# A change to a kernel

A Trainium2 kernel in raw Bass. Each change is traced through the code before it is run; then its result is given, and at the end why.

## The inputs

From the reference program:

~~~python
kernel_name = 'mk_seq_postln_d1_jaxref_r8_557d6e'
~~~

The reference program's inputs, by name, type and shape:

~~~text
L0_attn_x: float32 [8, 512, 128]
L0_attn_Wq: float32 [128, 128]
L0_attn_Wk: float32 [128, 64]
L0_attn_Wv: float32 [128, 64]
L0_attn_Wo: float32 [128, 128]
L0_attn_lambda_q1: float32 [4]
L0_attn_lambda_k1: float32 [4]
L0_attn_lambda_q2: float32 [4]
L0_attn_lambda_k2: float32 [4]
L0_attn_rms_w: float32 [8]
L0_ffn_router_w: float32 [128, 8]
L0_ffn_router_b: float32 [8]
L0_ffn_w1: float32 [8, 128, 1024]
L0_ffn_w2: float32 [8, 512, 128]
~~~

## The kernel

This version passes the check below. Parts that the changes do not touch are left out, as marked.

~~~python
import math
from contextlib import ExitStack
import numpy as np
import concourse.bass as bass
from concourse import mybir
F32 = mybir.dt.float32
BF16 = mybir.dt.bfloat16
U32 = mybir.dt.uint32
I32 = mybir.dt.int32
ALU = mybir.AluOpType
ACT = mybir.ActivationFunctionType
AX = mybir.AxisListType
B, T, E = 8, 512, 128
P = 128
H, KVH = 16, 8
HD = E // H // 2
NI = T // P
NX = 8
FFN = 512
NF = FFN // P
LAMBDA_INIT = 0.8 - 0.6 * math.exp(-0.3 * 12)
RMS_EPS, LN_EPS = 1e-6, 1e-5
MASKED = -1e30
BIG = 3e38
Q_PART = [0, 0, 0, 1, 1, 2]
K_PART = [0, 1, 2, 0, 1, 0]
TERMS = len(Q_PART)
L = 64
NB = T // L
MROW = 2 * TERMS * HD
VW = 2 * HD + 1
SUPER = KVH // 2
NS = B * SUPER
CH = [0, 8, 1, 7, 2, 6, 3, 5, 4]
NC = len(CH)
NU = 2 * NC
PHASES = NS + 12
LAG = 2
STEPS = [(0, 1), (2, 3), (3, 2), (4, 5), (5, 4), (6, 7), (7, 6), (8, 8)]
PV_AT = {3: [0], 5: [1], 6: [2], 7: [3], 8: [4]}
PV_TAIL_AT = {0: [5], 1: [6, 7]}
NPV = len(STEPS)
NEWTON = 15
SLOT = 256
NSLOT = B * T // SLOT + NX - 1
NTILE = B * T // P
RING = 4
XW = E + 2
PAIR_USES = [(2, "turn_max", 1), (4, "turn_ot", 3)]
BATCH_USES = [(6, "q", -4), (8, "q_swap", -4), (6, "k", -3), (8, "k_swap", -3), (2, "v", -1),
              (6, "turn_attn", 10), (8, "wo", 10), (6, "turn_x1", 11), (8, "router", 11)]
FOR_DVE = ("q", "q_swap", "k", "k_swap", "wo", "router")
def uses(g, t):
    found = []
    for slot, name, lag in PAIR_USES:
        if slot == t and 0 <= g - lag < NS:
            found.append((name, g - lag))
    for slot, name, lag in BATCH_USES:
        b = (g - lag) // SUPER
        if slot == t and (g - lag) % SUPER == 0 and (1 if lag < 0 else 0) <= b < B:
            found.append((name, b))
    return found
# ... lines 63 to 86 left out
NAT_NO, ST_NO, NAT_OUT, ST_OUT = rings()
NAT_RING, ST_RING = 2, 3
def build(nc, xT, x, wq, wv, wo, lam, rms, router_w, router_b, w12, c_rope, c_ident, c_mask, c_tri, c_iota,
          c_spare, c_pad, out):
    with ExitStack() as ctx:
        def sb(name, shape, dt=F32):
            return ctx.enter_context(nc.sbuf_tensor(name, shape, dt))
        def bank(name, width=512):
            return ctx.enter_context(nc.psum_tensor(name, [P, width], F32))
        def two_banks(name):
            return ctx.enter_context(nc.psum_tensor(name, [P, 2, 512], F32))
        def sem(name):
            return ctx.enter_context(nc.semaphore(name))
        qk_parts = nc.dram_tensor("qk_parts", (B, 2, TERMS, 2, 2, HD, KVH, T), BF16).ap()
        qk_apart = nc.dram_tensor("qk_apart", (B, 2, TERMS, 2, 2, HD, KVH, 2 * T), BF16).ap()
        max_rows = nc.dram_tensor("max_rows", (NS, 2, 2, NB, 3, 2, L), BF16).ap()
        x_sorted = nc.dram_tensor("x_sorted", (NSLOT * SLOT, XW), F32).ap()
# ... lines 104 to 132 left out
        qd = sb("qd", [P, KVH, T], BF16)
        kd = sb("kd", [P, KVH, T], BF16)
        qz = sb("qz", [P, KVH, NB, 2, L], BF16)
        kz = sb("kz", [P, KVH, NB, 2, L], BF16)
# ... lines 137 to 165 left out
        logit = sb("logit", [P, NTILE, NX])
        old = kz[:, :, :, :, :].rearrange("p k n j l -> p (k n j l)").bitcast(F32)
        RT, XS = NTILE * NX, RING * SLOT // P * XW
        rt = {n: old[:, RT * i:RT * i + RT].rearrange("p (n e) -> p n e", e=NX)
# ... lines 170 to 181 left out
        WB, SA = RING * 3 * FFN, NF * SLOT
# ... lines 183 to 213 left out
        s_split = [sem("s_split_q"), sem("s_split_k")]
        s_written = [sem("s_written_q"), sem("s_written_k")]
        s_apart = [sem("s_apart_q"), sem("s_apart_k")]
        s_stored = [sem("s_stored_q"), sem("s_stored_k")]
        s_vaug = sem("s_vaug")
        s_qz = [sem(f"s_qz{i}") for i in range(SUPER)]
        s_kz = [sem(f"s_kz{i}") for i in range(SUPER)]
        s_nat = sem("s_nat")
        s_nfree = sem("s_nfree")
        s_mt = sem("s_mt")
        s_msp = sem("s_msp")
        s_mw = sem("s_mw")
        s_mrow = [sem(f"s_mrow{i}") for i in range(SUPER)]
        s_st = sem("s_st")
        s_sfree = sem("s_sfree")
        s_pv = sem("s_pv")
# ... lines 230 to 256 left out
        LN_STEPS = 8
        STEADY = NSLOT // RING
        def slots(eng, body):
            for j in range(2 * RING):
                body(j, j // RING, j % RING)
            with eng.Fori(2, STEADY) as k:
                for n in range(RING):
                    body(RING * k + n, k, n)
            for n in range(NSLOT - RING * STEADY):
                body(RING * STEADY + n, STEADY, n)
        def wait(eng, s, n):
            if not isinstance(n, int) or n > 0:
                eng.wait_ge(s, n)
        def nat_wait(eng, no):
            if no >= NAT_RING:
                eng.wait_ge(s_nfree, NAT_OUT[no - NAT_RING])
        def st_wait(eng, no):
            if no >= ST_RING:
                eng.wait_ge(s_sfree, ST_OUT[no - ST_RING])
        def batch_of(g, lag):
            b = (g - lag) // SUPER
            return b if (g - lag) % SUPER == 0 and 0 <= b < B else None
        consts = [(ident[:, :], c_ident), (ident_b[:, :], c_mask[:, 0:P]), (wo_s[:, :], wo),
                  (tri[:, :, :], c_tri), (iota[:, :], c_iota),
                  (lam_s[:, :, :].rearrange("p a d -> p (a d)"), lam.partition_broadcast(P)),
                  (rw_s[:, :], router_w), (rms_s[:, :], rms), (rb_s[:, :], router_b.partition_broadcast(P))]
        ALL_CONST = 16 * len(consts)
        def write_parts(eng, bn, a):
            wait(eng, s_split[a], 5 * bn + 5)
            for term, part in enumerate((Q_PART, K_PART)[a]):
                eng.dma_start(qk_parts[bn, a, term].rearrange("j r d k t -> (j r d k) t"),
                              parts[:, a, part, :]).then_inc(s_written[a], 16)
        def write_apart(eng, bn, a):
            wait(eng, s_apart[a], 2 * bn + 2)
            for term, part in enumerate((Q_PART, K_PART)[a]):
                eng.dma_start(qk_apart[bn, a, term].rearrange("j r d k t -> (j r d k) t"),
                              apart[:, a, part, :, :, :].rearrange("p n j l -> p (n j l)"))\
                    .then_inc(s_stored[a], 16)
        def load_dense(eng, dst, bn, a, q, done):
            for r in range(2):
                eng.dma_start(dst[L * r:L * r + MROW, 2 * q:2 * q + 2, :].rearrange("p k t -> p (k t)"),
                              qk_parts[bn, a, :, :, r, :, 2 * q:2 * q + 2, :]
                              .rearrange("m j d k t -> (m j) d (k t)")).then_inc(done, 16)
        def load_apart(eng, dst, bn, a, q, r, done):
            eng.dma_start(dst[L * r:L * r + MROW, 2 * q:2 * q + 2, :, :, :].rearrange("p k n j l -> p (k n j l)"),
                          qk_apart[bn, a, :, :, r, :, 2 * q:2 * q + 2, :]
                          .rearrange("m j d k t -> (m j) d (k t)")).then_inc(done, 16)
        STORED = 16 * TERMS
        LOADED = 16 * 4
        spare = [(dst[L * r + MROW:L * r + L], n) for dst, n in ((qz[:, :, :, :, :].rearrange("p k n j l -> p (k n j l)"), 0),
                                                                 (kd[:, :, :].rearrange("p k t -> p (k t)"), 0),
                                                                 (kz[:, :, :, :, :].rearrange("p k n j l -> p (k n j l)"), 1),
                                                                 (qd[:, :, :].rearrange("p k t -> p (k t)"), 0))
                 for r in range(2)]
        @block.sync
        def _(sp):
            def max_out(s):
                wait(sp, s_sfree, ST_OUT[ST_NO["turn_max", s]])
                sp.dma_start(max_rows[s].rearrange("v r q k j l -> (v r q k) (j l)"), mturn[:, :]).then_inc(s_mw, 16)
            def max_in(s):
                q = s % SUPER
                wait(sp, s_mw, 16 * (s + 1))
                for r in range(2):
                    for v in range(2):
                        sp.dma_start(qd[L * r + MROW:L * r + MROW + 6, 2 * q + v, :]
                                     .rearrange("p (q l) -> p q l", l=L),
                                     max_rows[s, v, r].rearrange("q k j l -> (k j) q l")).then_inc(s_mrow[q], 16)
            sp.dma_start(xt_s[:, :, :, :], xT[:, 0]).then_inc(s_xt, 16)
            sp.dma_start(wq_s[:, :, :], wq).then_inc(s_w, 16)
            sp.dma_start(wv_s[:, :], wv).then_inc(s_w, 16)
            sp.dma_start(ident_h[:, :], c_mask[:, P:2 * P]).then_inc(s_w, 16)
            sp.dma_start(mask_h[:, :], c_mask[:, 2 * P:3 * P]).then_inc(s_w, 16)
            sp.dma_start(turned_h[:, :], c_mask[:, 3 * P:4 * P]).then_inc(s_w, 16)
            for dst, src in consts:
                sp.dma_start(dst, src).then_inc(s_const, 16)
            sp.dma_start(xn[:, :, :], x[0:T, :].rearrange("(i p) d -> p i d", p=P)).then_inc(s_xn, 16)
            write_apart(sp, 0, 0)
            write_parts(sp, 0, 1)
            write_parts(sp, 0, 0)
            write_apart(sp, 0, 1)
            wait(sp, s_stored[0], STORED)
            for r in range(2):
                load_apart(sp, qz, 0, 0, 0, r, s_qz[0])
            wait(sp, s_written[1], STORED)
            load_dense(sp, kd, 0, 1, 0, s_qz[0])
            wait(sp, s_first, 5)
            sp.dma_start(xt_s[:, :, :, :], xT[:, 1]).then_inc(s_xt, 16)
            for g in range(PHASES):
                s = g + 1
                if s < NS:
                    b, q = s // SUPER, s % SUPER
                    if s >= SUPER:
                        wait(sp, s_nat, NAT_NO["max", s - SUPER, NC - 1] + 1)
                    if q == 0:
                        wait(sp, s_stored[0], STORED * (b + 1))
                        wait(sp, s_written[1], STORED * (b + 1))
                    for r in range(2):
                        load_apart(sp, qz, b, 0, q, r, s_qz[q])
                    load_dense(sp, kd, b, 1, q, s_qz[q])
                if g == 0:
                    sp.dma_start(x_sorted, c_pad).then_inc(s_xzero, 16)
                s = g - 1
                if 0 <= s < NS:
                    b, q = s // SUPER, s % SUPER
                    if s >= SUPER:
                        wait(sp, s_st, ST_NO["exp", s - SUPER, NU - 1] + 1)
                    if q == 0:
                        wait(sp, s_written[0], STORED * (b + 1))
                        wait(sp, s_stored[1], STORED * (b + 1))
                    load_dense(sp, qd, b, 0, q, s_kz[q])
                    max_out(s)
                    load_apart(sp, kz, b, 1, q, 0, s_kz[q])
                    max_in(s)
                    load_apart(sp, kz, b, 1, q, 1, s_kz[q])
                for a in range(2):
                    b = batch_of(g, a - 3)
                    if b:
                        write_parts(sp, b, a)
                        write_apart(sp, b, a)
                b = batch_of(g, -1)
                if b and b + 1 < B:
                    wait(sp, s_sfree, ST_OUT[ST_NO["v", b]])
                    sp.dma_start(xt_s[:, :, :, :], xT[:, b + 1]).then_inc(s_xt, 16)
                b = batch_of(g, 11)
                if b is not None and b + 1 < B:
                    wait(sp, s_nfree, NAT_OUT[NAT_NO["wo", b]])
                    sp.dma_start(xn[:, :, :], x[(b + 1) * T:(b + 2) * T, :].rearrange("(i p) d -> p i d", p=P))\
                        .then_inc(s_xn, 16)
            sp.wait_ge(s_scat, 16 * NTILE)
            for j in range(NSLOT):
                wait(sp, s_ln, LN_STEPS * (j - RING) + 3)
                sp.dma_start(xs[:, j % RING, :, :], x_sorted[j * SLOT:(j + 1) * SLOT, :]
                             .rearrange("(a p) d -> p a d", p=P)).then_inc(s_xs[j % RING], 16)
            for par in range(2):
                sp.wait_ge(s_outs[par], 32 * ((NSLOT + 1 - par) // 2))
        @block.tensor
        def _(pe):
            def nat_bank(s, u):
                return nat_b[NAT_NO["max", s, u // 2] % NAT_RING][:, u % 2, :]
            def st_bank(s, u):
                return st_b[ST_NO["exp", s, u] % ST_RING]
            def nat_mask(s, u):
                i, r = CH[u // 2], u % 2
                bk, lo = nat_bank(s, u), L * r
                if 0 < i < NB:
                    pe.matmul(bk[:, :].rearrange("p (n t) -> p n t", t=L)[:, NB - 1 - i:NB:i, :],
                              ident_h[lo:lo + L, :], mask_h[lo:lo + L, :], start=True, stop=True)
                else:
                    pe.matmul(bk[:, T - L:T], ident_h[lo:lo + L, :], mask_h[lo:lo + L, 0:L], start=True, stop=True)
            def nat_a(s, u):
                i, r = CH[u // 2], u % 2
                bk, lo, kv, wa = nat_bank(s, u), L * r, 2 * (s % SUPER), L * (NB - i)
                m = pe.matmul(bk[:, 0:wa], qz[lo:lo + L, kv, NB - 1 - i].rearrange("p j l -> p (j l)"),
                              kd[lo:lo + L, kv, 0:wa], start=False, stop=True, skip_group_check=True)
                if i == 0 and u % 2:
                    m.then_inc(s_nat, 1)
            def nat_b_(s, u):
                i, r = CH[u // 2], u % 2
                bk, lo, kv, wa = nat_bank(s, u), L * r, 2 * (s % SUPER) + 1, L * (NB - i)
                m = pe.matmul(bk[:, wa:T], qz[lo:lo + L, kv, i - 1].rearrange("p j l -> p (j l)"),
                              kd[lo:lo + L, kv, 0:T - wa], start=False, stop=True, skip_group_check=True)
                if u % 2:
                    m.then_inc(s_nat, 1)
            def st_mask(s, u):
                i, r = CH[u // 2], 1 - u % 2
                bk, lo = st_bank(s, u), L * r
                if 0 < i < NB:
                    pe.matmul(bk[:, :].rearrange("p (n t) -> p n t", t=L)[:, 0:NB - i + 1:NB - i, :],
                              ident_h[lo:lo + L, :], turned_h[lo:lo + L, :], start=True, stop=True)
                else:
                    pe.matmul(bk[:, 0:L], ident_h[lo:lo + L, :], turned_h[lo:lo + L, 0:L], start=True, stop=True)
            def st_a(s, u):
                i, r = CH[u // 2], 1 - u % 2
                bk, lo, kv, wa = st_bank(s, u), L * r, 2 * (s % SUPER), L * (NB - i)
                m = pe.matmul(bk[:, 0:wa], kz[lo:lo + L, kv, i].rearrange("p j l -> p (j l)"), qd[lo:lo + L, kv, L * i:T],
                              start=False, stop=True, skip_group_check=True)
                if i == 0:
                    m.then_inc(s_st, 1)
            def st_b_(s, u):
                i, r = CH[u // 2], 1 - u % 2
                bk, lo, kv, wa = st_bank(s, u), L * r, 2 * (s % SUPER) + 1, L * (NB - i)
                pe.matmul(bk[:, wa:T], kz[lo:lo + L, kv, NB - i].rearrange("p j l -> p (j l)"), qd[lo:lo + L, kv, wa:T],
                          start=False, stop=True, skip_group_check=True).then_inc(s_st, 1)
            def scores(g, u):
                i = CH[u // 2]
                has_nat, has_st = g < NS, 0 <= g - LAG < NS
                if has_nat:
                    if u == 0:
                        wait(pe, s_qz[g % SUPER], LOADED * (g // SUPER + 1))
                    if u % 2 == 0:
                        nat_wait(pe, NAT_NO["max", g, u // 2])
                    nat_mask(g, u)
                if has_st:
                    s = g - LAG
                    if u == 0:
                        wait(pe, s_kz[s % SUPER], LOADED * (s // SUPER + 1))
                        wait(pe, s_mrow[s % SUPER], LOADED * (s // SUPER + 1))
                    st_wait(pe, ST_NO["exp", s, u])
                    st_mask(s, u)
                if has_nat and i < NB:
                    nat_a(g, u)
                if has_st and i < NB:
                    st_a(g - LAG, u)
                if has_nat and i:
                    nat_b_(g, u)
                if has_st and i:
                    st_b_(g - LAG, u)
            def pv(s, step):
                kv, vb = 2 * (s % SUPER), (s // SUPER) % 2
                of = STEPS[step]
                wait(pe, s_sfree, ST_OUT[ST_NO["exp", s, 2 * max(of) + 1]])
                if step == 0:
                    wait(pe, s_ot, s)
                    if s % SUPER == 0 and s:
                        wait(pe, s_sfree, ST_OUT[ST_NO["v", s // SUPER]])
                for v in range(2):
                    pos = of[v]
                    kb = CH[pos] if v == 0 else NB - CH[pos]
                    for r in range(2):
                        t = 2 * v + r
                        cols = prob[:, pos, r, 0:T - L * kb] if v == 0 else prob[:, pos, r, L * kb:T]
                        m = pe.matmul(pv_b[32 * t:32 * t + 32, L * kb:T], v_aug[:, vb, kv + v, kb, :], cols,
                                      start=kb == 0, stop=True, skip_group_check=True)
                m.then_inc(s_pv, 1)
            def project(name, bk):
                k = ["q", "q_swap", "k", "k_swap"].index(name)
                return pe.matmul(bk[:, :], wq_s[:, k, :], xt_s[:, :, 0, :], start=True, stop=True)
            def project_v(bk):
                for n in range(NB):
                    m = pe.matmul(bk[:, L * n:L * n + L],
                                  xt_s[:, n, :, :].rearrange("p j l -> p (j l)"), wv_s[:, :], start=True, stop=True)
                return m
            def use(name, n):
                if name in FOR_DVE:
                    no = NAT_NO[name, n]
                    bk, done = nat_b[no % NAT_RING][:, 0, :], s_nat
                    nat_wait(pe, no)
                else:
                    no = ST_NO[name, n]
                    bk, done = st_b[no % ST_RING], s_st
                    st_wait(pe, no)
                if name == "turn_max":
# ... lines 499 to 510 left out
                elif name == "wo":
                    wait(pe, s_sfree, ST_OUT[ST_NO["turn_attn", n]])
                    for i in range(NI):
                        m = pe.matmul(bk[:, i * P:(i + 1) * P], dt_s[:, i * P:(i + 1) * P], wo_n[:, :],
# ... lines 515 to 519 left out
                elif name == "router":
                    wait(pe, s_sfree, ST_OUT[ST_NO["turn_x1", n]])
                    for i in range(NI):
                        m = pe.matmul(bk[:, i * NX:(i + 1) * NX], x1t[:, i * P:(i + 1) * P], rw_s[:, :],
                                      start=True, stop=True)
                elif name == "v":
                    m = project_v(bk)
                else:
                    wait(pe, s_xt, 16 * (n + 1))
                    m = project(name, bk)
# ... lines 530 to 539 left out
            for a in range(2):
                pe.wait_ge(s_turned[a], 2)
            for g in range(PHASES):
                for t in range(NC):
                    for u in (2 * t, 2 * t + 1):
                        scores(g, u)
                    if 0 <= g - LAG < NS:
                        for step in PV_AT.get(t, []):
                            pv(g - LAG, step)
                    if 0 <= g - LAG - 1 < NS:
                        for step in PV_TAIL_AT.get(t, []):
                            pv(g - LAG - 1, step)
# ... lines 552 to 557 left out
            def turn_x(j, k, n):
                wait(pe, s_xs[n], 16 * (k + 1))
                wait(pe, s_xst, j)
                for a in range(SLOT // P):
                    m = pe.transpose(banks[4][:, a * P:(a + 1) * P], xs[:, n, a, 0:E], ident[:, :])
                m.then_inc(s_xturn, 1)
            def hidden(j, k, n):
                wait(pe, s_xst, j + 1)
                wait(pe, s_wg[n], 16 * (k + 1))
                for f in range(NF):
                    wait(pe, s_u, NF * (j - 1) + f + 1)
                    for h in range(2):
                        m = pe.matmul(banks[f][:, h * SLOT:(h + 1) * SLOT],
                                      wbuf[:, n, h * FFN + f * P:h * FFN + (f + 1) * P], xst[:, n % 2, :],
                                      start=h == 0, stop=True, skip_group_check=h == 1)
                    m.then_inc(s_h, 1)
            def down(j, n):
                wait(pe, s_u, NF * (j + 1))
                wait(pe, s_ln, LN_STEPS * (j - 2) + 3)
                for a in range(SLOT // P):
                    for f in range(NF):
                        m = pe.matmul(banks[5 + n % 2][:, a * P:(a + 1) * P],
                                      u_s[:, n % 2, f, a * P:(a + 1) * P],
                                      wbuf[:, n, 2 * FFN + f * P:2 * FFN + (f + 1) * P],
                                      start=f == 0, stop=f == NF - 1)
                m.then_inc(s_y, 1)
            def slot(j, k, n):
                hidden(j, k, n)
                if not isinstance(j, int) or j + 1 < NSLOT:
                    turn_x(j + 1, k + (n + 1) // RING, (n + 1) % RING)
                if not isinstance(j, int) or j >= 1:
                    down(j - 1, (n - 1) % RING)
# ... lines 590 to 594 left out
        def _(act):
            nc.scalar.dma_start(rope[:, :, :], c_rope).then_inc(s_rope, 16)
            for dst, n in spare:
                nc.scalar.dma_start(dst, c_spare[n, :, 0:dst.shape[1]]).then_inc(s_spare, 16)
            def exp(s, u):
                pos, r = u // 2, 1 - u % 2
                no = ST_NO["exp", s, u]
                wait(act, s_st, no + 1)
                if s:
                    step = max(n for n in range(NPV) if pos in STEPS[n])
                    wait(act, s_pv, NPV * (s - 1) + step + 1)
                nc.scalar.activation(prob[:, pos, r, :], st_b[no % ST_RING][:, :], ACT.Exp).then_inc(s_sfree, 1)
            def take_v(src, bn, done):
                for j in range(2):
                    nc.scalar.activation(v_aug[L * j:L * j + L, bn % 2, :, :, VW * j:VW * j + 2 * HD],
                                         src[L * j:L * j + L, :].rearrange("p (n k v) -> p k n v", k=KVH, v=2 * HD),
                                         ACT.Copy).then_inc(done, 1)
            def take(name, n):
                if name in FOR_DVE:
                    return
                no = ST_NO[name, n]
                bk = st_b[no % ST_RING]
                wait(act, s_st, no + 1)
                if name == "v":
                    wait(act, s_pv, NPV * SUPER * (n - 1))
                    take_v(bk, n, s_sfree)
                    return
                if name == "turn_max":
                    wait(act, s_mw, 16 * n)
                    dst, src = mturn[:, :], bk[0:96, 0:P // 2].bitcast(BF16)
                elif name == "turn_ot":
                    q = n % SUPER
                    if q == 0 and n:
                        wait(act, s_post, 4 * (n // SUPER - 1) + 1)
                    dst = on_s[:, :, 2 * q:2 * q + 2, :, :].rearrange("p i k r c -> p i (k r) c")
                    src = bk[:, :].rearrange("p (i t c) -> p i t c", i=NI, t=4)[:, :, :, 0:2 * VW]
                elif name == "turn_attn":
                    dst, src = dt_s[:, :], bk[:, :]
                else:
                    dst, src = x1t[:, :], bk[:, :]
                nc.scalar.activation(dst, src, ACT.Copy).then_inc(s_sfree, 1)
            def take_ot(s):
                wait(act, s_pv, NPV * (s + 1))
                nc.scalar.activation(ot[:, :], pv_b[:, :], ACT.Copy).then_inc(s_ot, 1)
            def part(a, k):
                wait(act, s_split[a], 2 * k + 1)
                nc.scalar.activation(parts[:, a, k, :], (rot, rest)[k][:, a, :], ACT.Copy).then_inc(s_split[a], 1)
# ... lines 642 to 649 left out
            nc.scalar.activation(lam_d[:, 2:4], lam_d[:, 0:2], ACT.Exp).then_inc(s_lexp, 1)
            for g in range(PHASES):
                for t in range(NC):
                    if t == 2 and 0 <= g - LAG - 1 < NS:
                        take_ot(g - LAG - 1)
                    if 0 <= g - LAG < NS:
                        exp(g - LAG, 2 * t)
                        exp(g - LAG, 2 * t + 1)
                    for name, n in uses(g, t):
                        take(name, n)
# ... lines 660 to 662 left out
            def normalise(j, k, n):
                wait(act, s_rs2, 3 * (j + 1))
                wait(act, s_outs[n % 2], 32 * (2 * k + n // 2))
                for a in range(SLOT // P):
                    nc.scalar.activation(ynorm[:, n % 2, a, :], ymix[:, n % 2, a, :], ACT.Identity,
                                         bias=shift2[:, n % 2, a:a + 1],
                                         scale=rstd2[:, n % 2, a:a + 1]).then_inc(s_norm, 1)
            def slot(j, k, n):
                for f in range(NF):
                    wait(act, s_h, NF * j + f + 1)
                    wait(act, s_u, NF * (j - 1) + f + 1)
                    nc.scalar.activation(sa[:, f, :], banks[f][:, 0:SLOT], ACT.Silu).then_inc(s_silu, 1)
                if not isinstance(j, int) or j >= 2:
                    normalise(j - 2, k - (n < 2), (n - 2) % RING)
            slots(act, slot)
# ... lines 678 to 680 left out
        def _(pool):
# ... lines 682 to 687 left out
            def split(bn, a, k):
                if k == 0:
                    wait(pool, s_turned[a], 2 * bn + 2)
                wait(pool, s_split[a], 5 * bn + k)
                if bn and k in (1, 3, 4):
                    wait(pool, s_written[a], STORED * bn)
                    wait(pool, s_apart[a], 2 * bn)
                if k == 0:
# ... lines 696 to 700 left out
                elif k == 3:
                    m = nc.gpsimd.tensor_copy(parts[:, a, 1, :], rest[:, a, :])
                else:
                    m = nc.gpsimd.tensor_tensor(parts[:, a, 2, :], rest[:, a, :], parts[:, a, 1, :], ALU.subtract)
                m.then_inc(s_split[a], 1)
            def split_max(s):
# ... lines 707 to 709 left out
                if s:
                    wait(pool, s_sfree, ST_OUT[ST_NO["turn_max", s - 1]])
                nc.gpsimd.tensor_copy(msplit[:, :, 0], src).then_inc(s_msp, 1)
                wait(pool, s_msp, n + 1)
# ... lines 714 to 719 left out
            NH = NI * KVH * 2
            def over_total(b):
                wait(pool, s_rl, 2 * b + 2)
                wait(pool, s_post, 4 * b)
                nc.gpsimd.tensor_tensor(at[:, :, :],
                                        on_s[:, :, :, :, :].rearrange("p i k r (j v) -> p (i k r j) v", v=VW)
                                        [:, :, 0:2 * HD],
                                        rl[:, :].unsqueeze(2).to_broadcast([P, 2 * NH, 2 * HD]), ALU.mult)\
                    .then_inc(s_post, 1)
            def difference(b):
                wait(pool, s_post, 4 * b + 1)
                pair = at[:, :, :].rearrange("p (n j) v -> p n j v", j=2)
                nc.gpsimd.tensor_tensor(dif[:, :, :], pair[:, :, 0, :], pair[:, :, 1, :], ALU.add).then_inc(s_post, 1)
            def square(b):
                wait(pool, s_post, 4 * b + 2)
                nc.gpsimd.tensor_tensor(sq[:, :, :], dif[:, :, :], dif[:, :, :], ALU.mult).then_inc(s_post, 1)
            def inverse_root(b):
                n = NEWTON * b
                for k in range(3):
                    m = n + 3 + 4 * k
                    wait(pool, s_newton, m)
                    nc.gpsimd.tensor_tensor(ny[:, :], rinv[:, :], rinv[:, :], ALU.mult).then_inc(s_newton, 1)
                    wait(pool, s_newton, m + 1)
                    nc.gpsimd.tensor_tensor(ny[:, :], ny[:, :], nv[:, :], ALU.mult).then_inc(s_newton, 1)
                    wait(pool, s_newton, m + 2)
                    nc.gpsimd.tensor_scalar(ny[:, :], ny[:, :], 1.5, None, ALU.add).then_inc(s_newton, 1)
                    wait(pool, s_newton, m + 3)
                    nc.gpsimd.tensor_tensor(rinv[:, :], rinv[:, :], ny[:, :], ALU.mult).then_inc(s_newton, 1)
            def rms_norm(b):
                wait(pool, s_newton, NEWTON * (b + 1))
                wait(pool, s_post, 4 * b + 3)
                if b:
                    wait(pool, s_sfree, ST_OUT[ST_NO["turn_attn", b - 1]])
                nc.gpsimd.tensor_tensor(dn[:, :, :], dif[:, :, :],
                                        rinv[:, :].unsqueeze(2).to_broadcast([P, NH, 2 * HD]), ALU.mult)\
                    .then_inc(s_post, 1)
            def layer_norm(b):
                wait(pool, s_bn, 8 * b + 8)
                wait(pool, s_rstd, 2 * b)
                wait(pool, s_x1, 4 * b)
                nc.gpsimd.tensor_scalar(vare[:, :], bag[:, :, 1], LN_EPS, None, ALU.add).then_inc(s_rstd, 1)
                wait(pool, s_rstd, 2 * b + 1)
                nc.gpsimd.tensor_tensor(rstd[:, :], vare[:, :], half[:, 0:NI], ALU.pow).then_inc(s_rstd, 1)
                wait(pool, s_rstd, 2 * b + 2)
                for i in range(NI):
                    nc.gpsimd.tensor_scalar(x1_all[:, NI * b + i, 0:E], res[:, i, :], bag[:, i, 0:1], rstd[:, i:i + 1],
                                            ALU.subtract, ALU.mult).then_inc(s_x1, 1)
            pool.wait_ge(s_vzero, 3)
            for k in (0, 2, 4):
                split(0, 1, k)
            for g in range(PHASES):
                for t in range(NC):
                    if t == 0 and 0 <= g - 1 < NS:
                        split_max(g - 1)
                    for a in range(2):
                        b = batch_of(g, a - 3)
                        if b and t < 5:
                            split(b, a, t)
                    b = batch_of(g, 6)
                    if b is not None:
                        if t == 6:
                            over_total(b)
                        if t == 7:
                            difference(b)
                        if t == 8:
                            square(b)
                    b = batch_of(g, 7)
                    if b is not None and t == 2:
                        inverse_root(b)
                    if b is not None and t == 3:
                        rms_norm(b)
                    b = batch_of(g, 11)
                    if b is not None and t == 0:
                        layer_norm(b)
            def weights(j):
                nc.gpsimd.indirect_dma_start(out=wbuf[:, j % RING, :], out_offset=None, in_=w12,
                                             in_offset=bass.IndirectOffsetOnAxis(es_u[:, j:j + 1], 0))\
                    .then_inc(s_wg[j % RING], 16)
            pool.wait_ge(s_x1, NI * B)
            pool.wait_ge(s_xzero, 16)
            pool.wait_ge(s_pos, 1)
            for n in range(NTILE):
                nc.gpsimd.indirect_dma_start(out=x_sorted, out_offset=bass.IndirectOffsetOnAxis(pos_u[:, n:n + 1], 0),
                                             in_=x1_all[:, n, :], in_offset=None).then_inc(s_scat, 16)
                if 1 <= n <= RING:
                    if n == 1:
                        pool.wait_ge(s_pos, 2)
                    weights(n - 1)
            def scatter(j):
                pool.wait_ge(s_norm, 2 * (j + 1))
                for a in range(SLOT // P):
                    nc.gpsimd.indirect_dma_start(out=out,
                                                 out_offset=bass.IndirectOffsetOnAxis(row_u[:, j % RING, a:a + 1], 0),
                                                 in_=ynorm[:, j % 2, a, :], in_offset=None)\
                        .then_inc(s_outs[j % 2], 16)
            for j in range(NSLOT):
                par = j % 2
                pool.wait_ge(s_ln, LN_STEPS * (j + 1))
                wait(pool, s_norm, 2 * (j - 1))
                nc.gpsimd.tensor_tensor(rstd2[:, par], var2[:, par], half[:, 0:2], ALU.pow).then_inc(s_rs2, 1)
                pool.wait_ge(s_rs2, 3 * j + 1)
                for a in range(SLOT // P):
                    nc.gpsimd.tensor_scalar(shift2[:, par, a:a + 1], bag2[:, par, a, 0:1], rstd2[:, par, a:a + 1],
                                            -1.0, ALU.mult, ALU.mult).then_inc(s_rs2, 1)
                if j + RING < NSLOT:
                    weights(j + RING)
                if j:
                    scatter(j - 1)
            scatter(NSLOT - 1)
        @block.vector
        def _(dve):
            V = nc.vector
# ... lines 832 to 834 left out
            def rotate(name, bn, src):
                k = ["q", "q_swap", "k", "k_swap"].index(name)
                wait(dve, s_split[k // 2], 5 * bn - 4)
                return V.tensor_tensor((rot1, rot2)[k % 2][:, k // 2, :], src[:, :], rope[:, k, :], ALU.mult)
            def set_apart(bn, a):
                wait(dve, s_split[a], 5 * bn + 5)
                wait(dve, s_stored[a], STORED * bn)
                for j in range(2):
                    V.tensor_copy(apart[L * j:L * j + L, a, :, :, j, :].rearrange("p k n l -> p (k n) l"),
                                  parts[L * j:L * j + L, a, :, :].rearrange("p k (n l) -> p (k n) l", l=L))\
                        .then_inc(s_apart[a], 1)
# ... lines 846 to 864 left out
            V.tensor_scalar(lam_n[:, :], lam_d[:, 3:4], lam_d[:, 2:3], -LAMBDA_INIT, ALU.subtract, ALU.add)\
                .then_inc(s_lam, 1)
            V.tensor_scalar(rms_c[:, :], rms_s[:, :], (1.0 - LAMBDA_INIT) * math.sqrt(2 * HD), None, ALU.mult)\
                .then_inc(s_lam, 1)
            dve.wait_ge(s_lam, 4)
            V.tensor_scalar(wo_n[:, :], wo_s[:, :], rms_c[:, 0:1], None, ALU.mult).then_inc(s_won, 1)
            def first_guess(b):
                n = NEWTON * b
                wait(dve, s_post, 4 * b + 3)
                wait(dve, s_newton, n)
                V.tensor_reduce(ss[:, :], sq[:, :, :], AX.X, ALU.add).then_inc(s_ss, 1)
                wait(dve, s_ss, 2 * b + 1)
                V.tensor_scalar(ss[:, :], ss[:, :], 2 * HD * RMS_EPS, None, ALU.add).then_inc(s_ss, 1)
                wait(dve, s_ss, 2 * b + 2)
                V.tensor_scalar(nv[:, :], ss[:, :], -0.5, None, ALU.mult).then_inc(s_newton, 1)
                V.tensor_scalar(nint[:, :], ss[:, :].bitcast(I32), 1, None, ALU.logical_shift_right)\
                    .then_inc(s_newton, 1)
                wait(dve, s_newton, n + 2)
                V.tensor_scalar(rinv[:, :].bitcast(I32), nint[:, :], -1.0, float(0x5F3759DF), ALU.mult, ALU.add)\
                    .then_inc(s_newton, 1)
            def row_max(s, t):
                no, i = NAT_NO["max", s, t], CH[t]
                if t == 0:
                    wait(dve, s_mt, 2 * (s - 1))
                wait(dve, s_nat, no + 1)
                V.tensor_reduce(mr[:, s % 2, :, i, i:i + NB],
                                nat_b[no % NAT_RING][:, :, :].rearrange("p r (n t) -> p r n t", t=L), AX.X, ALU.max)\
                    .then_inc(s_nfree, 1)
            def pair_max(s):
                wait(dve, s_nfree, NAT_OUT[NAT_NO["max", s, NC - 1]])
                wait(dve, s_msp, 4 * (s - 2) + 2)
                V.tensor_reduce(mt[:, s % 2, 0, :, ::-1], mr[:, s % 2, :, 0:NB, 0:NB], AX.X, ALU.max).then_inc(s_mt, 1)
                V.tensor_reduce(mt[:, s % 2, 1, :, :], mr[:, s % 2, :, 1:NC, NB:2 * NB], AX.X, ALU.max).then_inc(s_mt, 1)
            def take(name, n):
                if name not in FOR_DVE:
                    return
                no = NAT_NO[name, n]
                bk = nat_b[no % NAT_RING][:, 0, :]
                wait(dve, s_nat, no + 1)
                if name == "wo":
                    wait(dve, s_xn, 16 * (n + 1))
                    wait(dve, s_x1, 4 * n)
                    V.tensor_tensor(res[:, :, :], bk[:, :].rearrange("p (i d) -> p i d", i=NI), xn[:, :, :],
                                    ALU.add).then_inc(s_nfree, 1)
                    wait(dve, s_nfree, NAT_OUT[no])
                    for i in range(NI):
                        V.bn_stats(bst[:, i, :], res[:, i, :]).then_inc(s_bn, 1)
                    wait(dve, s_bn, 8 * n + 4)
                    dve.nop(nofuse=True)
                    for i in range(NI):
                        V.bn_aggr(bag[:, i, :], bst[:, i, :]).then_inc(s_bn, 1)
                elif name == "router":
                    V.tensor_tensor(logit[:, NI * n:NI * n + NI, :],
                                    bk[:, 0:NI * NX].rearrange("p (i e) -> p i e", i=NI),
                                    rb_s[:, :].unsqueeze(1).to_broadcast([P, NI, NX]), ALU.add)\
                        .then_inc(s_nfree, 1)
                else:
                    rotate(name, n, bk).then_inc(s_nfree, 1)
                    a = 0 if name in ("q", "q_swap") else 1
                    if name in ("q_swap", "k_swap"):
                        wait(dve, s_nfree, NAT_OUT[no])
                        dve.nop(nofuse=True).then_inc(s_turned[a], 2)
            wait(dve, s_mzero, 1)
            for g in range(PHASES):
                for t in range(NC):
                    if g < NS:
                        row_max(g, t)
                    for name, n in uses(g, t):
                        take(name, n)
                    if g < NS and t == NC - 1:
                        pair_max(g)
                    for a in range(2):
                        b = batch_of(g, a - 3)
                        if b and t == 5:
                            set_apart(b, a)
                    b = batch_of(g, 6)
                    if b is not None and t == 5:
                        wait(dve, s_sfree, ST_OUT[ST_NO["turn_ot", SUPER * b + SUPER - 1]])
                        V.reciprocal(rl[:, :], on_s[:, :, :, :, :].rearrange("p i k r (j v) -> p (i k r j) v", v=VW)
                                     [:, :, 2 * HD]).then_inc(s_rl, 1)
                        wait(dve, s_rl, 2 * b + 1)
                        second = rl[:, :].rearrange("p (n j) -> p n j", j=2)[:, :, 1]
                        V.tensor_scalar(second, second, lam_n[:, 0:1], None, ALU.mult).then_inc(s_rl, 1)
                    b = batch_of(g, 7)
                    if b is not None and t == 0:
                        first_guess(b)
            E_, D_ = rt, [P, NTILE, NX]
            count = [0]
            def step(ins):
                count[0] += 1
                ins.then_inc(s_route, 1)
                dve.wait_ge(s_route, count[0])
            io_k, io_j = iota[:, 0:16], iota[:, 16:16 + NSLOT]
            io_e, io_p = iota[:, 16 + NSLOT:16 + NSLOT + NX], iota[:, 16 + NSLOT + NX:17 + NSLOT + NX]
            io_t = iota[:, 17 + NSLOT + NX:]
            def over(a, shape, axis):
                return a.unsqueeze(axis).to_broadcast(shape)
            dve.wait_ge(s_nfree, NAT_OUT[-1])
            step(V.tensor_reduce(rmax[:, :], logit[:, :, :], AX.X, ALU.max))
            step(V.tensor_tensor(E_["d"][:, :, :], logit[:, :, :], over(rmax[:, :], D_, 2), ALU.subtract))
            step(V.tensor_tensor(E_["t"][:, :, :], logit[:, :, :], over(rmax[:, :], D_, 2), ALU.is_equal))
            step(V.scalar_tensor_tensor(E_["a"][:, :, :], E_["t"][:, :, :], -float(NX), over(io_e, D_, 1),
                                        ALU.mult, ALU.add))
            step(V.tensor_reduce(rmin[:, :], E_["a"][:, :, :], AX.X, ALU.min))
            dve.wait_ge(s_rexp, 1)
            step(V.tensor_reduce(rsum[:, :], E_["e"][:, :, :], AX.X, ALU.add))
            step(V.reciprocal(x1_all[:, :, E], rsum[:, :]))
            step(V.tensor_copy(x1_all[:, :, E + 1], io_t))
            step(V.tensor_copy(E_["z"][:, :, :], E_["a"][:, :, :]))
            step(V.tensor_tensor(E_["oh"][:, :, :], E_["a"][:, :, :], over(rmin[:, :], D_, 2), ALU.is_equal))
            dve.wait_ge(s_rank, 1)
            step(V.tensor_copy(E_["b"][:, :, :], banks[1][:, 0:NTILE * NX].rearrange("p (n e) -> p n e", e=NX)))
            step(V.tensor_copy(E_["a"][:, :, :], E_["b"][:, :, :]))
            cur, nxt, d = "b", "c", 1
            while d < NTILE:
                step(V.tensor_copy(E_[nxt][:, 0:d, :], E_[cur][:, 0:d, :]))
                step(V.tensor_tensor(E_[nxt][:, d:, :], E_[cur][:, d:, :], E_[cur][:, 0:NTILE - d, :], ALU.add))
                cur, nxt, d = nxt, cur, 2 * d
            total = E_[cur][:, NTILE - 1, :]
            cs = [P, NX, 16]
            step(V.tensor_tensor(cmp_n[:, :, :], over(total, cs, 2), over(io_k, cs, 1), ALU.is_gt))
            step(V.tensor_reduce(nsl[:, 0, :], cmp_n[:, :, :], AX.X, ALU.add))
            a = 0
            for d in (1, 2, 4):
                step(V.tensor_copy(nsl[:, a + 1, 0:d], nsl[:, a, 0:d]))
                step(V.tensor_tensor(nsl[:, a + 1, d:], nsl[:, a, d:], nsl[:, a, 0:NX - d], ALU.add))
                a += 1
            step(V.tensor_tensor(nsl[:, 4, :], nsl[:, 3, :], nsl[:, 0, :], ALU.subtract))
            step(V.tensor_scalar(nsl[:, 4, :], nsl[:, 4, :], float(SLOT), None, ALU.mult))
            step(V.tensor_tensor(E_[nxt][:, :, :], E_[cur][:, :, :], E_["a"][:, :, :], ALU.subtract))
            step(V.tensor_tensor(E_["t"][:, :, :], E_[nxt][:, :, :],
# ... lines 996 to 1005 left out
            def take_x(j, n):
                wait(dve, s_xturn, j + 1)
                wait(dve, s_h, NF * (j - 1))
                V.tensor_copy(xst[:, n % 2, :], banks[4][:, 0:SLOT]).then_inc(s_xst, 1)
            def mix(j, k, n):
# ... lines 1011 to 1027 left out
                wait(dve, s_ln, m + 7)
                V.tensor_scalar(var2[:, par], bag2[:, par, :, 1], LN_EPS, None, ALU.add).then_inc(s_ln, 1)
            def slot(j, k, n):
                for f in range(NF):
                    if f == NF - 1 and (not isinstance(j, int) or j + 1 < NSLOT):
                        take_x(j + 1, (n + 1) % RING)
                    wait(dve, s_silu, NF * j + f + 1)
                    if f == 0:
                        wait(dve, s_y, j - 1)
                    V.tensor_tensor(u_s[:, n % 2, f, :], sa[:, f, :], banks[f][:, SLOT:2 * SLOT], ALU.mult)\
                        .then_inc(s_u, 1)
                if not isinstance(j, int) or j >= 1:
                    mix(j - 1, k - (n == 0), (n - 1) % RING)
            take_x(0, 0)
            slots(dve, slot)
            mix(NSLOT - 1, (NSLOT - 1) // RING, (NSLOT - 1) % RING)
def kernel(L0_attn_x, L0_attn_Wq, L0_attn_Wk, L0_attn_Wv, L0_attn_Wo, L0_attn_lambda_q1, L0_attn_lambda_k1,
# ... lines 1045 to 1060 left out
    cos = np.cos(freqs).astype(f).T[dd % 2]
    sin = np.sin(freqs).astype(f).T[dd % 2] * np.where(dd < 2, 1, -1)[:, None]
    scale = HD ** -0.5
    rope = np.stack([cos * scale, sin * scale, cos, sin], 1).astype(f)
    before = (np.arange(P)[:, None] < np.arange(P)[None, :]).astype(f)
    iota = np.concatenate([np.arange(16) * SLOT, np.arange(NSLOT), np.arange(NX)]).astype(f)
    rows = np.arange(B * T, dtype=f).reshape(NTILE, P).T
    iota = np.concatenate([np.broadcast_to(iota, (P, iota.size)), np.arange(P, dtype=f)[:, None], rows], 1)
    pad = np.zeros((NSLOT * SLOT, XW), f)
    pad[:, E + 1] = B * T + np.arange(NSLOT * SLOT)
    row = np.arange(P) % L
    apart = (row[:, None] == row[None, :]).astype(f)
    causal = np.where(row[None, :] > row[:, None], MASKED, 0.0)
    spare = np.zeros((2, L - MROW, KVH, NB, 2, L))
    for j in range(2):
        spare[1, j:6:2, :, :, j] = -1
    spare = spare.reshape(2, L - MROW, KVH * NB * 2 * L)
    arrays = {
# ... lines 1079 to 1082 left out
        "rms": np.tile(np.asarray(L0_attn_rms_w), H)[:, None],
# ... lines 1084 to 1094 left out
    args = [nc.dram_tensor(k, v.shape, mybir.dt.from_np(v.dtype), kind="ExternalInput").ap()
            for k, v in arrays.items()]
    args.append(nc.dram_tensor("out_dram", (B * T + NSLOT * SLOT, E), F32, kind="ExternalOutput").ap())
# ... lines 1098 to 1101 left out
~~~

## The check

Each version is built for the chip and then run in the instruction-level simulator with its race detector on. The run must end, and the outputs must be finite and agree with the reference within bounds. A version can fail by a data race, a semaphore race, a deadlock, NaN or inf, wrong values, a read of memory that it has not written, or a refusal by the build. The simulator fills memory that was never written with NaN and refuses most reads of bytes that still belong to an earlier tile.

## Change 1, to the kernel above

~~~diff
--- before.py
+++ after.py
@@ -341,33 +341,42 @@
             load_dense(sp, kd, 0, 1, 0, s_qz[0])
             wait(sp, s_first, 5)
             sp.dma_start(xt_s[:, :, :, :], xT[:, 1]).then_inc(s_xt, 16)
-            for g in range(PHASES):
-                s = g + 1
-                if s < NS:
-                    b, q = s // SUPER, s % SUPER
-                    if s >= SUPER:
-                        wait(sp, s_nat, NAT_NO["max", s - SUPER, NC - 1] + 1)
-                    if q == 0:
-                        wait(sp, s_stored[0], STORED * (b + 1))
-                        wait(sp, s_written[1], STORED * (b + 1))
+            def row_operands(s, dst):
+                b, q = s // SUPER, s % SUPER
+                if s >= SUPER:
+                    wait(sp, s_nat, NAT_NO["max", s - SUPER, NC - 1] + 1)
+                if dst is qz:
+                    wait(sp, s_stored[0], STORED * (b + 1))
                     for r in range(2):
                         load_apart(sp, qz, b, 0, q, r, s_qz[q])
+                else:
+                    wait(sp, s_written[1], STORED * (b + 1))
                     load_dense(sp, kd, b, 1, q, s_qz[q])
+            def key_operands(s):
+                b, q = s // SUPER, s % SUPER
+                if s >= SUPER:
+                    wait(sp, s_st, ST_NO["exp", s - SUPER, NU - 1] + 1)
+                wait(sp, s_written[0], STORED * (b + 1))
+                wait(sp, s_stored[1], STORED * (b + 1))
+                load_dense(sp, qd, b, 0, q, s_kz[q])
+                for r in range(2):
+                    load_apart(sp, kz, b, 1, q, r, s_kz[q])
+            row_operands(1, qz)
+            row_operands(1, kd)
+            key_operands(0)
+            for g in range(PHASES):
                 if g == 0:
                     sp.dma_start(x_sorted, c_pad).then_inc(s_xzero, 16)
-                s = g - 1
-                if 0 <= s < NS:
-                    b, q = s // SUPER, s % SUPER
-                    if s >= SUPER:
-                        wait(sp, s_st, ST_NO["exp", s - SUPER, NU - 1] + 1)
-                    if q == 0:
-                        wait(sp, s_written[0], STORED * (b + 1))
-                        wait(sp, s_stored[1], STORED * (b + 1))
-                    load_dense(sp, qd, b, 0, q, s_kz[q])
-                    max_out(s)
-                    load_apart(sp, kz, b, 1, q, 0, s_kz[q])
-                    max_in(s)
-                    load_apart(sp, kz, b, 1, q, 1, s_kz[q])
+                if 0 <= g - 1 < NS:
+                    max_out(g - 1)
+                if g + 2 < NS:
+                    row_operands(g + 2, qz)
+                if 0 <= g - 1 < NS:
+                    max_in(g - 1)
+                if g + 2 < NS:
+                    row_operands(g + 2, kd)
+                if g + 1 < NS:
+                    key_operands(g + 1)
                 for a in range(2):
                     b = batch_of(g, a - 3)
                     if b:
@@ -784,9 +793,9 @@
                         if t == 8:
                             square(b)
                     b = batch_of(g, 7)
-                    if b is not None and t == 2:
+                    if b is not None and t == 3:
                         inverse_root(b)
-                    if b is not None and t == 3:
+                    if b is not None and t == 5:
                         rms_norm(b)
                     b = batch_of(g, 11)
                     if b is not None and t == 0:
@@ -935,10 +944,10 @@
                         pair_max(g)
                     for a in range(2):
                         b = batch_of(g, a - 3)
-                        if b and t == 5:
+                        if b and t == 7:
                             set_apart(b, a)
                     b = batch_of(g, 6)
-                    if b is not None and t == 5:
+                    if b is not None and t == 6:
                         wait(dve, s_sfree, ST_OUT[ST_NO["turn_ot", SUPER * b + SUPER - 1]])
                         V.reciprocal(rl[:, :], on_s[:, :, :, :, :].rearrange("p i k r (j v) -> p (i k r j) v", v=VW)
                                      [:, :, 2 * HD]).then_inc(s_rl, 1)
@@ -946,7 +955,7 @@
                         second = rl[:, :].rearrange("p (n j) -> p n j", j=2)[:, :, 1]
                         V.tensor_scalar(second, second, lam_n[:, 0:1], None, ALU.mult).then_inc(s_rl, 1)
                     b = batch_of(g, 7)
-                    if b is not None and t == 0:
+                    if b is not None and t == 2:
                         first_guess(b)
             E_, D_ = rt, [P, NTILE, NX]
             count = [0]
~~~

### Trace

1. Diff in order.
   - SP helper `row_operands(s, dst)`: loads qz from `qk_apart` or kd from `qk_parts`, incrementing `s_qz[q]`, with waits on `s_nat`, `s_stored[0]` and `s_written[1]`.
   - SP helper `key_operands(s)`: loads qd and kz, incrementing `s_kz[q]`, with waits on `s_st`, `s_written[0]` and `s_stored[1]`.
   - SP prologue: `row_operands(1, qz)`, `row_operands(1, kd)`, `key_operands(0)`.
   - SP loop: order is now `max_out(g-1)`, rows of g+2 into qz, `max_in(g-1)`, rows of g+2 into kd, keys of g+1, then the unchanged `write_parts`/`write_apart` block.
   - Pool: `inverse_root` t 2→3, `rms_norm` t 3→5 (`s_newton`, `s_post`, rinv, ny, dn).
   - DVE: `set_apart` t 5→7 (apart, `s_apart`), reciprocal t 5→6 (rl, `s_rl`), `first_guess` t 0→2 (ss, nv, nint, rinv).

2. Constants. HD = 128//16//2 = 4, TERMS = 6, MROW = 48, STORED = 96, LOADED = 64, SUPER = 4, NS = 32, PHASES = 44. Each q still gets two `load_apart` and two `load_dense` increments on `s_qz[q]`, split by destination: `if dst is qz` issues 2×16 and the else branch issues 2×16, in total 64 = LOADED. `key_operands` gives 2×16 + 2×16 = 64 on `s_kz[q]`. `max_in` gives four DMAs of 16 on `s_mrow[q]`. All thresholds in `scores` match.

3. Prologue. `row_operands(1, …)` has b = 0, q = 1. It waits for `s_stored[0]` ≥ 96 and `s_written[1]` ≥ 96. SP has issued `write_apart(sp, 0, 0)` and `write_parts(sp, 0, 1)` before. `key_operands(0)` waits for `s_written[0]` ≥ 96 and `s_stored[1]` ≥ 96, and both `write_parts(sp, 0, 0)` and `write_apart(sp, 0, 1)` stand above it in SP's program. Could this wait hold back something that batch 0 needs? `wait(sp, s_first, 5)` and the load of xT[:, 1] already precede it, and `c_pad` is needed only by Pool after the phases. It ends.

4. Do the early key loads collide with the spare rows? `load_dense(sp, qd, …)` writes rows L·r to L·r+47, while the ACT spare DMAs write `dst[L * r + MROW:L * r + L]`, rows 48 to 63 and 112 to 127. Those are disjoint. The max rows go to L·r+48 to L·r+53 and are written by `max_in` as before, behind `s_mw`.

5. Phase g = 0. `max_out` is skipped. `row_operands(2, qz)` and `row_operands(2, kd)`: b = 0, q = 2, no `s_nat` wait, other thresholds 96, met. `key_operands(1)`: threshold 96, met. In the write block, `batch_of(0, -3)` has 3 % 4 ≠ 0 and `batch_of(0, -2)` has 2 % 4 ≠ 0, so nothing is written.

6. Phase g = 1. `max_out(0)` waits for the ACT copy of turn_max 0, which `PAIR_USES` puts at phase 1, slot 4. PE needs `s_qz[1]` ≥ 64, supplied by the prologue. `row_operands(3, qz)`, `max_in(0)`, `row_operands(3, kd)` and `key_operands(2)` all stay in batch 0, the row and key loads with threshold 96, `max_in(0)` with `s_mw` ≥ 16. Then a = 0: `batch_of(1, -3)` = 4//4 = 1, so `write_parts(sp, 1, 0)` waits for `s_split[0]` ≥ 10 and `write_apart(sp, 1, 0)` waits for `s_apart[0]` ≥ 4. DVE supplies the latter at phase 1, t = 7, needing nothing from SP beyond what is loaded. For a = 1, `batch_of(1, -2)` has 3 % 4 ≠ 0: nothing of k for batch 1 is written yet.

7. Phase g = 2, first half. `max_out(1)`, then `row_operands(4, qz)`: b = 1, q = 0. It waits for `s_nat` at the last max use of s = 0, which PE reaches in phase 0, and for `s_stored[0]` ≥ 192. The first 96 came from batch 0 and the next 96 from phase 1's `write_apart(sp, 1, 0)`. This passes. `max_in(1)` then follows.

8. Phase g = 2, second half. Which instruction raises `s_written[1]` to the value that `row_operands(4, kd)` needs? That call executes `wait(sp, s_written[1], STORED * (b + 1))`, with b = 4//4 = 1: threshold 192. The semaphore is incremented in `write_parts`: `.then_inc(s_written[a], 16)`, six times per call. Up to here only `write_parts(sp, 0, 1)` has run, giving 96. The call for batch 1, a = 1 is in the loop `for a in range(2): b = batch_of(g, a - 3)`; `batch_of(2, -2)` = 4//4 = 1, so it is issued in this same phase, g = 2, below the wait. SP handles its own stream in program order, so it stands at the wait for 192 and never issues the six DMAs that would lift 96 to 192.

9. Could another engine issue those writes? The printed SP block issues `write_parts(sp, b, a)` for both a and every b ≥ 1. Another engine issuing them too would add a further 96 per batch, and the counts STORED·(b+1) of the passing kernel would no longer mean batch b. The earlier kernel asked for this threshold at s = g + 1 = 4, so in phase 3, one phase after the write at g = 2. The load moved to g + 2 while the k write stayed at lag −2; the q write at lag −3 is why the qz half passes.

10. What follows the stop. SP issues no `key_operands(3)`, so `s_kz[3]` stays at 0, and no kd load for s = 4. PE in phase 4 waits for `s_qz[0]` ≥ 128, where only 64 plus the two qz loads (32) arrive, 96 in all. PE stops, then DVE and ACT, and at last the `s_scat` and `s_outs` waits are never reached.

11. Is there a race before that point? For s < 4 each q has its own kv columns 2q, 2q+1 of qz, kd, qd and kz, written for the first time. The first reuse, the qz load of s = 4 over s = 0, is behind `s_nat`. Each `s_qz[q]` carries one round of 64 before that load; its round-two 32 increments come after PE has passed the round-one wait, since `s_nat` for s = 0's last chunk was waited. No semaphore race shows.

12. Remaining moves. `set_apart` at t = 7 still follows Pool's split at t 0 to 4 through `s_split[a]` ≥ 5·bn+5. The reciprocal at t = 6 of phase 4b+6 feeds `over_total` at t = 6 through `s_rl` ≥ 2b+2, with no return dependence within the phase. `first_guess` at t = 2 feeds `inverse_root` through `s_newton` ≥ 15b+3. These hold by their waits, and would first run after phase 2 except for `set_apart` of batch 1. The insides of split and split_max are partly left out; step 8 does not rest on them.

13. Weighing. The self-wait of SP in phase 2 is certain on every schedule, and no earlier race, NaN or refusal was found. The forecast is a deadlock: SP waits for `s_written[1]` ≥ 192 while the DMAs that would supply it stand behind it on SP.

Verdict before the run: it deadlocks (chance of passing: 3 in 100).

### Result

The version deadlocked.

~~~text
DeadlockException: Deadlock detected!
simulate(): machine quiescent with 12 timeline(s) still parked — deadlock:
  Core 0: SP waits for an instruction of its own.
  The program has branches, so an instruction said to be still to come may never run.
  Core 0: SP is stuck at I-175 (DMACopy, kernel.py:297): s_written_k (Sem119) is 96 and must be >= 192. SP I-184 (DMACopy, kernel.py:287) would add 16, but comes 7 instructions after this wait, on the same engine; 41 more instructions would add to it.
  Core 0: DVE is stuck at I-11553 (TensorReduce, kernel.py:899): s_nat (Sem133) is 40 and must be >= 41. PE I-1569 (Matmult, kernel.py:418) would add 1, but comes 8 instructions after I-1558, where PE is stuck; 291 more instructions would add to it.
  Core 0: ACT is stuck at I-7817 (EventSemaphore, just before kernel.py:615): s_st (Sem142) is 41 and must be >= 42. PE I-1565 (Matmult, kernel.p
~~~

## Trying a fix

Step 8 found it: SP's I-175 is the batch 1 kd wait, with s_written_k at 96 against 192, and I-184 is the first k write behind it. The 42 remaining increments (one plus 41) are six for each of batches 1 to 7.

~~~diff
--- before.py
+++ after.py
@@ -374,6 +374,4 @@
                 if 0 <= g - 1 < NS:
                     max_in(g - 1)
-                if g + 2 < NS:
-                    row_operands(g + 2, kd)
                 if g + 1 < NS:
                     key_operands(g + 1)
@@ -383,4 +381,6 @@
                         write_parts(sp, b, a)
                         write_apart(sp, b, a)
+                if g + 2 < NS:
+                    row_operands(g + 2, kd)
                 b = batch_of(g, -1)
                 if b and b + 1 < B:
~~~

In phase 4b-2 the k writes now precede the kd wait for batch b, with max_in and key_operands ahead of both. The writes wait only for Pool's split and for set_apart at t = 7 of that phase, while kd of g + 2 is first needed two phases on. Counts stay 64 per load round. The main risk is a hidden fault: phases after 2 have never run with the earlier loads and the moved DVE and Pool slots. Chance of passing: 85 in 100.

The patched version passed the check.

The patch cures the fault: every phase now runs in the simulator; it was not run on a chip. It gives up a little of the kd load's lead: in every phase the load now stands behind `key_operands(g + 1)` and its waits, and in phases 4b-3 also behind the q writes, neither of which the cure needs. The forecast's "phases after 2 have never run with the earlier loads" is false: only SP stopped in phase 2. PE had finished phase 3, and `set_apart` had run at t = 7. The slot moves were not tested alone.

## Why change 1 failed

The deciding rule comes from the code and the message: one engine's stream cannot pass a wait that only its own later instructions meet. The Trainium skill's page on DMA says a semaphore wait happens on the issuing sequencer before dispatch, so a chip would hang too. Before the change, rows were loaded for g + 1, so the first row load of each batch after batch 0 came one phase after that batch's k write.

The trace in hindsight. The forecast was right, and step 8 decided it. One detail of step 6 is false: it puts turn_max 0 at phase 1, slot 4, but the entry `(2, "turn_max", 1)` of `PAIR_USES` gives slot 2, and slot 4 belongs to `turn_ot`. The forecast does not rest on it.

The result also bears out step 10. `s_nat` at 40 is 4·9 max uses plus q, q_swap, k and k_swap of batch 1. `s_st` at 41 is 36 exp uses, three turn_max, one turn_ot and one v. PE therefore finished phase 3 and stopped early in phase 4, likely at the `s_qz[0]` ≥ 128 wait.

The patched version settles the doubts of steps 11 and 12 for the simulator: the early loads of qz, qd and kz and the shifted Pool and DVE slots stay in it, and kd is still loaded for g + 2.

To carry over. When a wait is moved earlier in an engine's stream, compute for the first trip of each new batch which instructions must lift the awaited semaphore to its threshold, and check that none of those it cannot do without is issued later in the same stream. Do this for each operand separately: here the q write had one phase more of lead than the k write.
